# A change to a kernel

A Trainium2 kernel in raw Bass. Each change is traced through the code before it is run; then its result is given, and at the end why.

## The inputs

From the reference program:

~~~python
kernel_name = 'mk_adaln_ffn_d1_seqx_r8_3888e0'
~~~

The reference program's inputs, by name, type and shape:

~~~text
x: float32 [8, 128, 256]
cond_2048: float32 [8, 256]
L0_cond_Wq: float32 [128, 128]
L0_cond_Wk: float32 [128, 128]
L0_cond_Wv: float32 [128, 128]
L0_cond_b: float32 [1]
L0_ffn_w_gate: float32 [1024, 256]
L0_ffn_w_up: float32 [1024, 256]
L0_ffn_w_down: float32 [256, 1024]
L0_ffn_ln_weight: float32 [1024]
~~~

## The kernel

This version passes the check below. Parts that the changes do not touch are left out, as marked.

~~~python
import concourse.bass as bass
from concourse import mybir
from contextlib import ExitStack
B, C, T = 8, 128, 256
NH, DH = 16, 8
I = 1024
P = 128
NHP = NH // 2
QT = T // P
SPLITS = ((0, 0), (0, 1), (0, 2), (1, 0), (1, 1), (2, 0))
SLOTS = 8
MAX_ROWS = slice(5 * SLOTS + 6, 11 * SLOTS, SLOTS)
BIAS_ROWS = slice(5 * SLOTS + 7, 11 * SLOTS, SLOTS)
LOADS = 2 * len(SPLITS) + 2
SCALE = 1.0 / DH ** 0.5
NEG = 1.0e30
EPS = 1e-5
RMS_EPS = 1e-6
QMAX = 127.0
MAGIC = 12582912.0
GROUPS = (0, 1, 3, 5, B)
HEAD_COLS = 2 * (DH + 1)
PAIR_COLS = 2 * HEAD_COLS
BF16_ONES = 1.0019378662109375
LAG = 1
FIRST, LAST = -1, B
QK_SLOTS = {(-1, 2): 4, (-1, 3): 5, (-1, 7): 6, (0, 4): 7}
V_SLOTS = {(-1, 0): 3, (-1, 1): 4, (-1, 4): 5, (-1, 5): 6, (-1, 6): 7}
VALUES_AT = ((4, 5), (6,), (7,), (), (0,), (1,), (2,), (3,))
T_BANKS = 3
INTS_SLOT = (5, 3)
WEIGHT_SUM_SLOTS = {(-1, 4): (0,), (-1, 5): (1,), (-1, 7): (2,), (0, 0): (3,), (0, 5): (4,)}
LAST_SUM_SLOT = (0, 6)
WEIGHT_TOTAL_SLOT = (1, 1)
EARLY = (("qk", 1), ("v", 0), ("qk", 2), ("v", 1), ("v", 2), ("qk", 3))
AHEAD = 3
HIDDEN_T_AT = {3: (1,), 4: (2,), 5: (3,), 6: (4, 5), 7: (6,)}
KNOWN = B - 2
NP_RING = 8
RING = 4
def has(b):
    return 0 <= b < B
def steps(n):
    return range(8 if n < B else 4)
def extra_units(n, k):
    names = []
    if (n, k) in QK_SLOTS:
        names.append(("qk", QK_SLOTS[n, k]))
    if (n, k) in V_SLOTS:
        names.append(("v", V_SLOTS[n, k]))
    if k == 2 and has(n):
        names.append(("rows", 2 * n + 1))
    if k == INTS_SLOT[n == LAST] and has(n - 2):
        names.append(("ints", n - 2))
    if k == 4 and has(n - 1):
        names.append(("ypos", n - 1))
    if k == 6 and has(n + 1):
        names.append(("rows", 2 * n + 2))
    if k == 7 and has(n - 1):
        names.append(("ych", n - 1))
    if (n, k) == WEIGHT_TOTAL_SLOT:
        names.append(("total", 0))
    return names
def unit_numbers():
    order = list(EARLY)
    for n in range(FIRST, LAST + 1):
        for k in steps(n):
            pair = 8 * n + k - LAG
            ongoing = 0 <= pair < 8 * B
            halves = [("t", 2 * pair), ("t", 2 * pair + 1)] if ongoing else []
            if has(n + 1):
                order += halves[:1] + extra_units(n, k) + halves[1:]
            else:
                order += halves + extra_units(n, k)
    order += [("ypos", B - 1), ("ych", B - 1)]
    return {name: u for u, name in enumerate(order)}
def adaln_ffn_kernel(nc, x, cond, wqkT, wvT, att_b, wgT, wuT, wdT, ln_w, out):
    f32 = mybir.dt.float32
    bf16 = mybir.dt.bfloat16
    ALU = mybir.AluOpType
    ACT = mybir.ActivationFunctionType
    AX = mybir.AxisListType
    bias_scr = nc.dram_tensor("bias_scr", (B, 2, 3, T), bf16).ap()
    ctx = ExitStack()
    with ctx:
        def sb(name, shape, dt):
            return ctx.enter_context(nc.sbuf_tensor(name, shape, dt))
        def pb(name, shape, dt):
            return ctx.enter_context(nc.psum_tensor(name, shape, dt))
        def sem(name):
            return ctx.enter_context(nc.semaphore(name))
        x_sb = sb("x_sb", [P, B, T], f32)
        mask_bc = sb("mask_bc", [P, B, T], f32)
        mask8 = sb("mask8", [B, T], f32)
        b8 = sb("b8", [B, 1], f32)
        bias_t = sb("bias_t", [B, 4, T], f32)
        bias_parts = sb("bias_parts", [B, 1, 3, T], bf16)
        ones6 = sb("ones6", [6, 1, T], bf16)
        zeros6 = sb("zeros6", [6, 1, T], bf16)
        wqk_sb = sb("wqk_sb", [P, 2, C], f32)
        wv_sb = sb("wv_sb", [P, C], f32)
        idle_rows = sb("idle_rows", [P, 2 * T], bf16)
        ident_f = sb("ident_f", [P, P], f32)
        ident_b = sb("ident_b", [P, P], bf16)
        ones_f = sb("ones_f", [P, P], f32)
        qk_f = sb("qk_f", [P, 4, 2, T], f32)
        qk_r = sb("qk_r", [P, 2, T], f32)
        parts = sb("parts", [P, 2, 2, 3, T], bf16)
        k_st = [sb(f"k_st{r}", [P, NHP, T], bf16) for r in range(RING)]
        q_st = [sb(f"q_st{r}", [P, NHP, T], bf16) for r in range(RING)]
        v_pad = sb("v_pad", [P, B, QT, NHP, PAIR_COLS], f32)
        maxes = sb("maxes", [P, 2, 2, 16], f32)
        nm_t = sb("nm_t", [P, 2, 16], f32)
        nm_parts = sb("nm_parts", [P, QT, 2, 3, 4], bf16)
        nm_rows = sb("nm_rows", [24, 2, QT * P], bf16)
        probs = sb("probs", [P, NP_RING, 2, T], f32)
        y_raw = sb("y_raw", [P, 2, T], f32)
        y_rec = sb("y_rec", [P, 16, 2], f32)
        y_n = sb("y_n", [P, QT, C], f32)
        y_amax = sb("y_amax", [P, B], f32)
        y_step = sb("y_step", [P, B], f32)
        y_qs = sb("y_qs", [P, B], f32)
        y_m = sb("y_m", [P, T], f32)
# ... lines 124 to 128 left out
        w_sums = sb("w_sums", [P, 3], f32)
        w_mean = sb("w_mean", [P, 3], f32)
        w_inv = sb("w_inv", [P, 3], f32)
        ln_bc = sb("ln_bc", [P, I], f32)
        g_scale = sb("g_scale", [P, B], f32)
        g_half = sb("g_half", [P, B], f32)
        u_scale = sb("u_scale", [P, B], f32)
        u_sq = sb("u_sq", [P, B], f32)
# ... lines 137 to 196 left out
        yq_scale = sem("yq_scale")
        scales_ready = sem("scales_ready")
        gate_ready = sem("gate_ready")
        up_ready = sem("up_ready")
# ... lines 201 to 221 left out
        def t_bank(u):
            return t_ps[:, u % T_BANKS].rearrange("p e t -> p (e t)")
        down_ps = [y_ps, t_bank(2)]
        def freed(name):
            return unit_free[unit[name] % T_BANKS]
        def wait_taken(engine, name):
            engine.wait_ge(freed(name), unit[name] // T_BANKS + 1)
        def load_part(queue, b, side, part):
            stack = (q_st, k_st)[side][b % RING]
            for slot in range(len(SPLITS)):
                if SPLITS[slot][side] == part:
                    queue.dma_start(stack[slot::SLOTS], parts[:, b % 2, side, part, :]).then_inc(stack_in[b % RING], 16)
        def load_mask(queue, r):
            b0, b1 = GROUPS[r], GROUPS[r + 1]
            queue.dma_start(mask_bc[:, b0:b1, :].rearrange("p b t -> p (b t)"),
                         cond[b0:b1].rearrange("b t -> (b t)").partition_broadcast(P)).then_inc(mask_bc_in[r], 16)
        def load_weights(queue, q):
            m, half = divmod(q, 2)
            n_a = (1, 1, 4)[m]
            src = (wgT, wuT, wdT)[m].rearrange("(h a p) n -> h p a n", p=P, a=n_a)[half]
            queue.dma_start(w_f[:, m, 1024 * half:1024 * half + 1024].rearrange("p (a n) -> p a n", a=n_a), src)\
              .then_inc(w_in[q], 16)
        def load_high(queue, b, side):
            queue.wait_ge(hi_ready, b + 1)
            load_part(queue, b, side, 0)
        def load_low(queue, b, sides):
            for part in (1, 2):
                queue.wait_ge(parts_step, 3 * b + 1 + part)
                for side in sides:
                    load_part(queue, b, side, part)
        def slot_number(n, k):
            return 8 * (n - (B - 1)) + k
        block = ctx.enter_context(nc.Block())
        @block.sync
        def _(sp):
            def load_x(r):
                b0, b1 = GROUPS[r], GROUPS[r + 1]
                sp.dma_start(x_sb[:, b0:b1, :], x[b0:b1].rearrange("b c t -> c b t")).then_inc(x_in[r], 16)
            def load_rows(b):
                if b < RING:
                    sp.wait_ge(q_zeroed, b + 1)
                    sp.wait_ge(k_zeroed, b + 1)
                    sp.wait_ge(small_const, 2)
                    sp.dma_start(q_st[b % RING][BIAS_ROWS], ones6[:, :, :].to_broadcast([6, NHP, T]))\
                      .then_inc(stack_in[b % RING], 16)
                else:
                    sp.wait_ge(unit_ready, unit["t", 16 * (b - RING + 1) - 1] + 1)
                    sp.dma_start(q_st[b % RING][MAX_ROWS], zeros6[:, :, :].to_broadcast([6, NHP, T]))\
                      .then_inc(stack_in[b % RING], 16)
            def load_bias(b):
                if b == 0:
                    sp.wait_ge(bias_stored, 16)
                sp.dma_start(k_st[b % RING][BIAS_ROWS],
                             bias_scr[b].rearrange("i k t -> (i k) t").unsqueeze(1).to_broadcast([6, NHP, T]))\
                  .then_inc(stack_in[b % RING], 16)
            def load_max_rows(b, tau):
                g = 2 * b + tau
                wait_taken(sp, ("rows", g))
                sp.dma_start(q_st[b % RING][MAX_ROWS, 4 * tau:4 * tau + 4, :], nm_rows[:, g % 2, :])\
                  .then_inc(nm_in[g % 2], 16)
# ... lines 282 to 321 left out
        def _(pool):
# ... lines 323 to 383 left out
            def quantize_weights(step):
# ... lines 385 to 392 left out
                elif k == 1:
                    pool.wait_ge(w_rounded, m + 1)
                    pool.tensor_scalar(w_f[:, m, :], w_f[:, m, :], MAGIC + 1.0, MAGIC - 1.0, ALU.min, ALU.max)\
                        .then_inc(w_clipped, 1)
                else:
                    pool.wait_ge(w_clipped, m + 1)
                    pool.tensor_scalar(w_q[:, m, :], w_f[:, m, :], 1.0, -MAGIC, ALU.mult, ALU.add)\
# ... lines 400 to 414 left out
            def weight_low_half(b):
                pool.wait_ge(hid_done, 2 * b + 1)
                if b >= 3:
                    pool.wait_ge(hm_done, b - 2)
                pool.tensor_tensor(hw[:, b % 3, 0:512], hid[:, b % 2, 0, :], ln_bc[:, 0:512], ALU.mult)\
                    .then_inc(low_product, 1)
            def hidden_rms(b):
                c = slice(b, b + 1)
                pool.wait_ge(hms_done, b + 1)
                pool.tensor_tensor(h_rs[:, c], h_ms[:, c], half_neg[:, :], ALU.pow).then_inc(hs_pool, 1)
                pool.wait_ge(hs_pool, 2 * b + 1)
                pool.tensor_scalar(h_lim[:, c], h_ms[:, c], h_rs[:, c], u_eps[:, c], ALU.mult, ALU.mult)\
                    .then_inc(hs_pool, 1)
            def round_hidden(b):
                pool.wait_ge(step_done, 2 * b + 2)
                if b >= 3:
                    pool.wait_ge(hT_ready, 2 * b - 4)
                pool.tensor_scalar(h_m[:, b % 3, :], hw[:, b % 3, :], h_qs[:, b:b + 1], MAGIC, ALU.mult, ALU.add)\
                    .then_inc(hm_done, 1)
# ... lines 434 to 446 left out
        def _(act):
            def take(name):
                act.wait_ge(unit_ready, unit[name] + 1)
                return t_bank(unit[name])
            def exponentials(t):
                src = take(("t", t))
                if t >= NP_RING:
                    act.wait_ge(pv_done, (t - NP_RING) // 2 + 1)
                act.activation(probs[:, t % NP_RING].rearrange("p e t -> p (e t)"), src, ACT.Exp, scale=SCALE)\
                   .then_inc(freed(("t", t)), 1)
            def copy_qk(b):
                src = take(("qk", b))
                if b >= 4:
                    act.wait_ge(parts_step, 3 * (b - 4) + 1)
                act.activation(qk_f[:, b % 4].rearrange("p a t -> p (a t)"), src, ACT.Copy)\
                   .then_inc(freed(("qk", b)), 1)
            def place_values(b):
                src = take(("v", b))
                vv = src[:, 0:QT * C].rearrange("p (a s d) -> p a s d", s=2, d=DH)
                dst = v_pad[:, b].rearrange("p k a (s n) -> p (k a) s n", s=2)
                act.activation(dst[:, :, :, 0:DH], vv, ACT.Copy).then_inc(freed(("v", b)), 1)
            def copy_max_rows(g):
                src = take(("rows", g))
                if g >= 2:
                    act.wait_ge(nm_in[g % 2], 16 * (g // 2))
                act.activation(nm_rows[:, g % 2, :], src.bitcast(bf16)[0:24, 0:QT * P], ACT.Copy)\
                   .then_inc(freed(("rows", g)), 1)
            def quantize_y(b):
                act.wait_ge(yq_scale, 3 * b + 3)
                if b:
                    act.wait_ge(unit_ready, unit["ints", b - 1] + 1)
                src = take(("ych", b))
                act.activation(y_m[:, :], src[:, 0:T], ACT.Copy, bias=MAGIC, scale=y_qs[:, b:b + 1])\
                    .then_inc(freed(("ych", b)), 1)
            def copy_y_ints(b):
                src = take(("ints", b))
                act.activation(ffn_x[:, :, b, :], src[:, 0:T].rearrange("p (a c) -> p a c", a=QT), ACT.Copy, bias=-MAGIC)\
                    .then_inc(freed(("ints", b)), 1)
            def copy_y(b):
                act.wait_ge(pv_done, 8 * (b + 1))
                if b:
                    act.wait_ge(unit_ready, unit["ypos", b - 1] + 1)
                act.activation(y_raw[:, :, :].rearrange("p a t -> p (a t)"), y_ps[:, :], ACT.Copy)\
                    .then_inc(y_raw_ready, 1)
            def sum_weights(q):
                m, part = divmod(q, 2)
                act.wait_ge(w_in[q], 16)
                if q:
                    act.wait_ge(abs_done, q)
                act.activation(hid_sq[:, :], w_f[:, m, 1024 * part:1024 * part + 1024], ACT.Abs,
                               accum_out=w_abs[:, q:q + 1]).then_inc(abs_done, 1)
            act.dma_start(mask8[:, :], cond).then_inc(mask_in, 16)
            act.dma_start(b8[:, :], att_b.partition_broadcast(B)).then_inc(mask_in, 16)
            load_mask(act, 0)
            act.wait_ge(qk0_ready, 1)
            act.activation(qk_f[:, 0, 0, :], s_ps[:, 0, 0, 0, :], ACT.Copy).then_inc(q0_copied, 1)
            act.wait_ge(k_zeroed, 1)
            act.wait_ge(hi_ready, 1)
            load_part(act, 0, 1, 0)
            copy_qk(1)
            act.wait_ge(parts_step, 2)
            load_part(act, 0, 1, 1)
            act.wait_ge(parts_step, 3)
            load_part(act, 0, 1, 2)
            place_values(0)
            copy_qk(2)
            place_values(1)
            place_values(2)
            act.wait_ge(k_zeroed, 2)
            load_high(act, 1, 1)
            copy_qk(3)
            load_low(act, 1, (1,))
            for q in range(4):
                load_weights(act, q)
            def tanh_unit(u):
                b, f = divmod(u, 2)
                if u == 0:
                    act.wait_ge(scales_ready, 6)
                act.wait_ge(gate_ready, u + 1)
                if u >= 2:
                    act.wait_ge(hid_done, u - 1)
                act.activation(silu_g[:, f, :], s_ps[:, f, 0].rearrange("p a t -> p (a t)"), ACT.Tanh,
                               scale=g_half[:, b:b + 1]).then_inc(silu_done, 1)
            def silu_unit(u):
                b, f = divmod(u, 2)
                if b == KNOWN:
                    act.wait_ge(scales_ready, 12)
                act.wait_ge(gate_ready, u + 1)
                act.wait_ge(hid_done, u - 1)
                act.activation(silu_g[:, f, :], s_ps[:, f, 0].rearrange("p a t -> p (a t)"), ACT.Silu,
                               scale=g_scale[:, b:b + 1]).then_inc(silu_done, 1)
            def square_hidden(b):
                act.wait_ge(hid_done, 2 * b + 2)
                if b:
                    act.wait_ge(sq_done, b)
                act.activation(hid_sq[:, :], hid[:, b % 2].rearrange("p f n -> p (f n)"), ACT.Square,
                               accum_out=h_ssq[:, b:b + 1]).then_inc(sq_done, 1)
            def hidden_mean(b):
                act.wait_ge(sq_done, b + 1)
                act.activation(h_ms[:, b:b + 1], h_ssq[:, b:b + 1], ACT.Copy, bias=RMS_EPS, scale=u_sq[:, b:b + 1])\
                    .then_inc(hms_done, 1)
            def copy_last_ints():
                act.wait_ge(last_ints_ready, 1)
                act.activation(ffn_x[:, :, B - 1, :], t_bank(2)[:, 0:T].rearrange("p (a c) -> p a c", a=QT), ACT.Copy,
                               bias=-MAGIC).then_inc(last_ints_copied, 1)
            def copy_hidden_t(b, f):
                act.wait_ge(hT_ready, 2 * b + f + 1)
                if b >= 2 and f == 0:
                    act.wait_ge(down_ready, b - 1)
                act.activation(h_T[:, b % 2, 4 * f:4 * f + 4].rearrange("p a t -> p (a t)"), t_bank(f), ACT.Copy,
                               bias=-MAGIC).then_inc(hT_copied, 1)
            for n in range(FIRST, LAST + 1):
                for k in steps(n):
                    pair = 8 * n + k - LAG
                    ongoing = 0 <= pair < 8 * B
                    if k == 2 and has(n - 1):
                        copy_y(n - 1)
                    if k == 0 and has(n - 2):
                        quantize_y(n - 2)
                    if ongoing:
                        exponentials(2 * pair)
                    if ongoing and not has(n + 1):
                        exponentials(2 * pair + 1)
                    if (n, k) in QK_SLOTS:
                        copy_qk(QK_SLOTS[n, k])
                    if (n, k) in V_SLOTS:
                        place_values(V_SLOTS[n, k])
                    if k == 2 and has(n):
                        copy_max_rows(2 * n + 1)
                    if k == INTS_SLOT[n == LAST] and has(n - 2):
                        copy_y_ints(n - 2)
                    if k == 6 and has(n + 1):
                        copy_max_rows(2 * n + 2)
                    if (n, k) == WEIGHT_TOTAL_SLOT:
                        src = take(("total", 0))
                        act.activation(w_tot[:, :], src[:, 0:6], ACT.Copy).then_inc(freed(("total", 0)), 1)
                    if ongoing and has(n + 1):
                        exponentials(2 * pair + 1)
                    for q in WEIGHT_SUM_SLOTS.get((n, k), ()):
                        sum_weights(q)
                    s = slot_number(n, k)
                    if 0 < s and s % 2:
                        tanh_unit(s // 2)
                    if s in (5, 9):
                        square_hidden(s // 4 - 1)
                        hidden_mean(s // 4 - 1)
            def take_hidden_t(b):
                copy_hidden_t(b, 0)
                copy_hidden_t(b, 1)
            silu_unit(2 * AHEAD)
            square_hidden(AHEAD - 1)
            hidden_mean(AHEAD - 1)
            silu_unit(2 * AHEAD + 1)
            quantize_y(B - 1)
            for b in range(AHEAD, B):
                square_hidden(b)
                hidden_mean(b)
                if b == AHEAD:
                    take_hidden_t(0)
                if b == AHEAD + 1:
                    copy_last_ints()
                if b + 1 < B:
                    silu_unit(2 * b + 2)
                    silu_unit(2 * b + 3)
                for c in HIDDEN_T_AT[b]:
                    take_hidden_t(c)
            take_hidden_t(B - 1)
        @block.vector
        def _(dve):
            def clear_stacks(r):
                dve.memset(q_st[r][:, :, :].rearrange("p h t -> p (h t)").bitcast(f32), 0.0).then_inc(q_zeroed, 1)
                dve.memset(k_st[r][:, :, :].rearrange("p h t -> p (h t)").bitcast(f32), BF16_ONES).then_inc(k_zeroed, 1)
            clear_stacks(0)
            blocks = v_pad[:, :, :, :, :].rearrange("p b k a n -> p (b k a) n")
            dve.memset(blocks[:, :, DH + 1:HEAD_COLS], 0.0).then_inc(v_zeroed, 1)
            heads = v_pad[:, :, :, :, :].rearrange("p b k a (s n) -> p (b k a s) n", s=2)
            dve.memset(heads[:, :, DH:DH + 1], 1.0).then_inc(v_zeroed, 1)
            lot, qk = parts[:, 0], qk_f[:, 0]
            dve.wait_ge(qk0_ready, 2)
            dve.wait_ge(mask_bc_in[0], 16)
            dve.tensor_tensor(qk[:, 1, :], s_ps[:, 0, 1, 0, :], mask_bc[:, 0, :], ALU.mult).then_inc(k_masked, 1)
            dve.wait_ge(k_masked, 1)
            dve.wait_ge(q0_copied, 1)
            dve.tensor_copy(lot[:, :, 0, :], qk).then_inc(hi_ready, 1)
            dve.wait_ge(hi_ready, 1)
            dve.tensor_tensor(qk_r[:, :, :], qk, lot[:, :, 0, :], ALU.subtract).then_inc(parts_step, 1)
            dve.wait_ge(parts_step, 1)
            dve.tensor_copy(lot[:, :, 1, :], qk_r[:, :, :]).then_inc(parts_step, 1)
            dve.wait_ge(parts_step, 2)
            dve.tensor_tensor(lot[:, :, 2, :], qk_r[:, :, :], lot[:, :, 1, :], ALU.subtract).then_inc(parts_step, 1)
            for r in range(1, RING):
                clear_stacks(r)
            def sum_last_weights():
                dve.wait_ge(w_in[5], 16)
                dve.tensor_reduce(w_abs[:, 5:6], w_f[:, 2, 1024:2048], AX.X, ALU.add, apply_absolute_value=True)\
                   .then_inc(last_abs_done, 1)
            def mean_weights():
                wait_taken(dve, ("total", 0))
                dve.tensor_reduce(w_sums[:, :], w_tot[:, :].rearrange("p (m q) -> p m q", q=2), AX.X, ALU.add)\
                   .then_inc(wscale_step, 1)
                dve.wait_ge(wscale_step, 1)
                dve.tensor_scalar(w_mean[:, :], w_sums[:, :], 1.0 / (I * T), EPS, ALU.mult, ALU.max)\
                   .then_inc(wscale_step, 1)
                dve.wait_ge(wscale_step, 2)
                dve.reciprocal(w_inv[:, :], w_mean[:, :]).then_inc(wscale_step, 1)
            def normalize_y(b):
                u = unit["ypos", b]
                y = t_bank(u).rearrange("p (a n) -> p a n", n=32)[:, :, 0:2 * (DH + 1)]
                y = y.rearrange("p a (s n) -> p a s n", s=2)
                dve.wait_ge(unit_ready, u + 1)
                dve.reciprocal(y_rec[:, :, :].unsqueeze(3), y[:, :, :, DH:DH + 1]).then_inc(yn_step, 1)
                dve.wait_ge(yn_step, b + 1)
                if b:
                    dve.wait_ge(unit_ready, unit["ych", b - 1] + 1)
                dve.tensor_tensor(y_n[:, :, :].rearrange("p q (a s d) -> p (q a) s d", s=2, d=DH), y[:, :, :, 0:DH],
                                  y_rec[:, :, :].unsqueeze(3).to_broadcast([P, 16, 2, DH]), ALU.mult)\
                   .then_inc(freed(("ypos", b)), 1)
            def scale_y(b):
                u = unit["ych", b]
                dve.wait_ge(unit_ready, u + 1)
                dve.tensor_reduce(y_amax[:, b:b + 1], t_bank(u)[:, 0:T], AX.X, ALU.max,
                                  apply_absolute_value=True).then_inc(yq_scale, 1)
                dve.wait_ge(yq_scale, 3 * b + 1)
                dve.tensor_scalar(y_step[:, b:b + 1], y_amax[:, b:b + 1], EPS, 1.0 / QMAX, ALU.max, ALU.mult)\
                   .then_inc(yq_scale, 1)
                dve.wait_ge(yq_scale, 3 * b + 2)
                dve.reciprocal(y_qs[:, b:b + 1], y_step[:, b:b + 1]).then_inc(yq_scale, 1)
            def scale_tokens(g):
                c = slice(0, KNOWN) if g == 0 else slice(KNOWN, B)
                dve.tensor_scalar(g_scale[:, c], y_step[:, c], w_mean[:, 0:1], None, ALU.mult).then_inc(scales_ready, 1)
                dve.tensor_scalar(g_half[:, c], y_step[:, c], w_mean[:, 0:1], 0.5, ALU.mult, ALU.mult)\
                   .then_inc(scales_ready, 1)
                dve.tensor_scalar(u_scale[:, c], y_step[:, c], w_mean[:, 1:2], None, ALU.mult).then_inc(scales_ready, 1)
                dve.wait_ge(scales_ready, 6 * g + 3)
                dve.scalar_tensor_tensor(out=u_sq[:, c], in0=u_scale[:, c], scalar=1.0 / I, in1=u_scale[:, c],
                                         op0=ALU.mult, op1=ALU.mult).then_inc(scales_ready, 1)
                dve.tensor_scalar(u_down[:, c], u_scale[:, c], w_mean[:, 2:3], None, ALU.mult).then_inc(scales_ready, 1)
                dve.tensor_scalar(u_tmp[:, c], u_scale[:, c], 1.0 / EPS, None, ALU.mult).then_inc(u_tmp_done, 1)
                dve.wait_ge(u_tmp_done, g + 1)
                dve.reciprocal(u_eps[:, c], u_tmp[:, c]).then_inc(scales_ready, 1)
            def tanh_gate_times_up(u):
                b, f = divmod(u, 2)
                dve.wait_ge(silu_done, u + 1)
                dve.scalar_tensor_tensor(out=silu_g[:, f, :], in0=silu_g[:, f, :], scalar=1.0,
                                         in1=s_ps[:, f, 0].rearrange("p a t -> p (a t)"), op0=ALU.add, op1=ALU.mult)\
                   .then_inc(gated, 1)
                dve.wait_ge(gated, u + 1)
                dve.wait_ge(up_ready, u + 1)
                if b >= 2:
                    dve.wait_ge((low_product, high_product)[f], b - 1)
                    dve.wait_ge(sq_done, b - 1)
                dve.scalar_tensor_tensor(out=hid[:, b % 2, f, :], in0=silu_g[:, f, :], scalar=g_half[:, b:b + 1],
                                         in1=s_ps[:, f, 1].rearrange("p a t -> p (a t)"), op0=ALU.mult, op1=ALU.mult)\
                   .then_inc(hid_done, 1)
            def gate_times_up(u):
                b, f = divmod(u, 2)
                dve.wait_ge(silu_done, u + 1)
                dve.wait_ge(up_ready, u + 1)
                if b >= 2:
                    dve.wait_ge((low_product, high_product)[f], b - 1)
                    dve.wait_ge(sq_done, b - 1)
                dve.tensor_tensor(hid[:, b % 2, f, :], silu_g[:, f, :], s_ps[:, f, 1].rearrange("p a t -> p (a t)"),
                                  ALU.mult).then_inc(hid_done, 1)
            def weight_high_half(b):
                dve.wait_ge(hid_done, 2 * b + 2)
                if b == 0:
                    dve.wait_ge(ln_in, 16)
                if b >= 3:
                    dve.wait_ge(hm_done, b - 2)
                dve.tensor_tensor(hw[:, b % 3, 512:I], hid[:, b % 2, 1, :], ln_bc[:, 512:I], ALU.mult)\
                   .then_inc(high_product, 1)
            def hidden_maximum(b):
                dve.wait_ge(low_product, b + 1)
                dve.wait_ge(high_product, b + 1)
                dve.tensor_reduce(h_amax[:, b:b + 1], hw[:, b % 3, :], AX.X, ALU.max, apply_absolute_value=True)\
                   .then_inc(amax_done, 1)
            def hidden_steps(b):
                c = slice(b, b + 1)
                dve.wait_ge(hs_pool, 2 * b + 2)
                dve.wait_ge(amax_done, b + 1)
                dve.tensor_scalar(h_step[:, c], h_amax[:, c], h_lim[:, c], 1.0 / QMAX, ALU.max, ALU.mult)\
                   .then_inc(step_done, 1)
                dve.wait_ge(step_done, 2 * b + 1)
                dve.reciprocal(h_qs[:, c], h_step[:, c]).then_inc(step_done, 1)
                dve.tensor_scalar(h_os[:, c], h_step[:, c], h_rs[:, c], u_down[:, c], ALU.mult, ALU.mult)\
                   .then_inc(os_done, 1)
            def round_last_hidden():
                b = B - 1
                dve.wait_ge(step_done, 2 * b + 2)
                dve.wait_ge(hT_ready, 2 * b - 4)
                for f in range(2):
                    cols = slice(512 * f, 512 * f + 512)
                    dve.tensor_scalar(h_m[:, b % 3, cols], hw[:, b % 3, cols], h_qs[:, b:b + 1], MAGIC,
                                      ALU.mult, ALU.add).then_inc(last_hm_done, 1)
            def add_residual(b):
                dve.wait_ge(down_ready, b + 1)
                dve.wait_ge(os_done, b + 1)
                if b >= 2:
                    dve.wait_ge(out_done[b % 2], 16 * (b // 2))
                dve.scalar_tensor_tensor(out=o_sb[:, b % 2, :], in0=down_ps[b % 2][:, 0:T], scalar=h_os[:, b:b + 1],
                                         in1=x_sb[:, b, :], op0=ALU.mult, op1=ALU.add).then_inc(o_ready, 1)
            for n in range(FIRST, LAST + 1):
                for k in steps(n):
                    if (n, k) == LAST_SUM_SLOT:
                        sum_last_weights()
                    if (n, k) == (1, 2):
                        mean_weights()
                    if k == 4 and has(n - 1):
                        normalize_y(n - 1)
                    if k == 7 and has(n - 1):
                        scale_y(n - 1)
                    if has(n + 1):
                        b = n + 1
                        c = 8 * b + k
                        v, qt = divmod(k, 2)
                        tau, s = divmod(v, 2)
                        dve.wait_ge(s_ready, c + 1)
                        if b >= 2 and k % 4 == 0:
                            dve.wait_ge(nm_step, 5 * (2 * (b - 2) + tau) + 5)
                        dst = maxes[:, b % 2, tau, 8 * qt:8 * qt + 8].rearrange("p (i s e) -> p i s e", s=2, e=2)
                        dve.tensor_reduce(dst[:, :, s, :], s_ps[:, c % 2], AX.X, ALU.max).then_inc(s_maxed, 1)
                    s = slot_number(n, k)
                    if s == 0:
                        scale_tokens(0)
                    if 0 < s and s % 2:
                        u = s // 2
                        tanh_gate_times_up(u)
                        if u % 2:
                            weight_high_half(u // 2)
                        if u == 4:
                            hidden_steps(0)
                        if u in (2, 4):
                            hidden_maximum(u // 2 - 1)
                        if u == 5:
                            hidden_steps(1)
            normalize_y(B - 1)
            hidden_maximum(AHEAD - 1)
            for b in range(AHEAD, B):
                gate_times_up(2 * b)
                if b == AHEAD:
                    scale_y(B - 1)
                if has(b - 4):
                    add_residual(b - 4)
                hidden_steps(b - 1)
                gate_times_up(2 * b + 1)
                weight_high_half(b)
                if b == AHEAD:
                    scale_tokens(1)
                hidden_maximum(b)
            add_residual(B - 4)
            hidden_steps(B - 1)
            round_last_hidden()
            for b in range(B - 3, B):
                add_residual(b)
        @block.tensor
        def _(pe):
            def give(name):
                u = unit[name]
                if u >= T_BANKS:
                    pe.wait_ge(unit_free[u % T_BANKS], u // T_BANKS)
                return t_bank(u)
            def add_weight_sums():
                dst = give(("total", 0))
                pe.wait_ge(small_const, 4)
                pe.wait_ge(abs_done, 5)
                pe.wait_ge(last_abs_done, 1)
                pe.matmul(dst[:, 0:6], ones_f[:, :], w_abs[:, :], start=True, stop=True).then_inc(unit_ready, 1)
            def project_qk(b):
                dst = give(("qk", b))
                if b in GROUPS:
                    pe.wait_ge(x_in[GROUPS.index(b)], 16)
                for side in range(2):
                    last = pe.matmul(dst[:, side * T:side * T + T], wqk_sb[:, side, :], x_sb[:, b, :],
                                     start=True, stop=True)
                last.then_inc(unit_ready, 1)
            def project_v(b):
                dst = give(("v", b))
                if b == 0:
                    pe.wait_ge(wv_in, 16)
                for kt in range(QT):
                    last = pe.matmul(dst[:, kt * C:kt * C + C], x_sb[:, b, kt * P:kt * P + P], wv_sb[:, :],
                                     start=True, stop=True)
                last.then_inc(unit_ready, 1)
            def scores(b, k, i, e):
                v, qt = divmod(k, 2)
                c = 8 * b + k
                if i == 0 and e == 0:
                    if k == 0:
                        pe.wait_ge(stack_in[b % RING], 16 * LOADS * (b // RING + 1))
                    if c >= 2:
                        pe.wait_ge(s_maxed, c - 1)
                hp = 2 * v + e
                rows = slice(64 * i, 64 * i + 64)
                mm = pe.matmul(s_ps[:, c % 2, i, e, :], q_st[b % RING][rows, hp, qt * P:qt * P + P],
                               k_st[b % RING][rows, hp, :], start=True, stop=True)
                if i == 1 and e == 1:
                    mm.then_inc(s_ready, 1)
            def scores_t(pair, i, e):
                b, w = divmod(pair, 8)
                v, kt = divmod(w, 2)
                t = 2 * pair + 1 - i
                hp = 2 * v + e
                if w % 4 == 0 and i == 1 and e == 0:
                    g = 2 * b + v // 2
                    pe.wait_ge(nm_in[g % 2], 16 * (g // 2 + 1))
                u = unit["t", t]
                if e == 0:
                    pe.wait_ge(unit_free[u % T_BANKS], u // T_BANKS)
                rows = slice(64 * i, 64 * i + 64)
                mm = pe.matmul(t_ps[:, u % T_BANKS, e, :], k_st[b % RING][rows, hp, kt * P:kt * P + P],
                               q_st[b % RING][rows, hp, :], start=True, stop=True)
                if e == 1:
                    mm.then_inc(unit_ready, 1)
            def values(pair):
                b, w = divmod(pair, 8)
                v, kt = divmod(w, 2)
                tau, s = divmod(v, 2)
                for i in range(2):
                    wait_taken(pe, ("t", 2 * pair + i))
                if pair == 0:
                    pe.wait_ge(v_zeroed, 2)
                if w == 0 and b:
                    pe.wait_ge(y_raw_ready, b)
                for e in range(2):
                    for i in range(2):
                        j = 2 * i + e
                        a = 4 * tau + 2 * i + e
                        last = pe.matmul(y_ps[32 * j:32 * j + HEAD_COLS, tau * T:tau * T + T],
                                         v_pad[:, b, kt, a, (DH + 1) * s:(DH + 1) * s + HEAD_COLS],
                                         probs[:, (2 * pair + 1 - i) % NP_RING, e, :],
                                         start=(s == 0 and kt == 0), stop=(s == 1 and kt == 1))
                last.then_inc(pv_done, 1)
            def transpose_maxes(g):
                dst = give(("rows", g)).bitcast(bf16)
                pe.wait_ge(ident_ready, 4)
                pe.wait_ge(nm_step, 5 * g + 5)
                for qt in range(QT):
                    last = pe.transpose(dst[0:24, qt * P:qt * P + P],
                                        nm_parts[:, qt].rearrange("p i k h -> p (i k h)"), ident_b[:, :])
                last.then_inc(unit_ready, 1)
            def y_to_positions(b):
                dst = give(("ypos", b))
                pe.wait_ge(y_raw_ready, b + 1)
                for qt in range(QT):
                    for tau in range(2):
                        a = 2 * qt + tau
                        last = pe.transpose(dst[:, a * P:a * P + P], y_raw[:, tau, qt * P:qt * P + P], ident_f[:, :])
                last.then_inc(unit_ready, 1)
            def y_to_channels(b):
                dst = give(("ych", b))
                wait_taken(pe, ("ypos", b))
                for qt in range(QT):
                    last = pe.transpose(dst[:, qt * P:qt * P + P], y_n[:, qt, :], ident_f[:, :])
                last.then_inc(unit_ready, 1)
            def y_ints_to_positions(b):
                dst = give(("ints", b))
                wait_taken(pe, ("ych", b))
                for tt in range(QT):
                    last = pe.transpose(dst[:, tt * P:tt * P + P], y_m[:, tt * P:tt * P + P], ident_f[:, :])
                last.then_inc(unit_ready, 1)
            def keep_array_busy(times):
                for _ in range(times):
                    pe.matmul(y_ps[:, :], idle_rows[:, 0:P], idle_rows[:, :],
                              start=True, stop=True)
# ... lines 911 to 927 left out
            def gate(u):
                b, f = divmod(u, 2)
                if u == 0:
                    pe.wait_ge(w_ready, 2)
                    pe.wait_ge(s_maxed, 8 * B)
                if b < B - 1:
                    wait_taken(pe, ("ints", b))
                else:
                    pe.wait_ge(last_ints_copied, 1)
                if u >= 2:
                    pe.wait_ge(hid_done, u - 1)
                times_weights(u, 0).then_inc(gate_ready, 1)
            def up(u):
                times_weights(u, 1).then_inc(up_ready, 1)
            def times_weights(u, m):
                b, f = divmod(u, 2)
                for a in range(QT):
                    last = pe.matmul(s_ps[:, f, m].rearrange("p a t -> p (a t)"), ffn_x[:, a, b, :],
                                     w_q[:, m, a * I + 512 * f:a * I + 512 * f + 512],
                                     start=(a == 0), stop=(a == QT - 1))
                return last
            def gate_and_up(u):
                gate(u)
                up(u)
            def transpose_hidden(b, f):
                if b < B - 1:
                    pe.wait_ge(hm_done, b + 1)
                else:
                    pe.wait_ge(last_hm_done, f + 1)
                if b == 0:
                    pe.wait_ge(unit_free[f], len(range(f, len(unit), T_BANKS)))
                if b:
                    pe.wait_ge(hT_copied, 2 * b + f - 1)
                for c in range(4):
                    last = pe.transpose(t_bank(f)[:, c * P:c * P + P],
                                        h_m[:, b % 3, 512 * f + c * P:512 * f + c * P + P], ident_f[:, :])
                last.then_inc(hT_ready, 1)
            def last_ints_to_positions():
                pe.wait_ge(unit_free[2], len(range(2, len(unit), T_BANKS)))
                for tt in range(QT):
                    last = pe.transpose(t_bank(2)[:, tt * P:tt * P + P], y_m[:, tt * P:tt * P + P], ident_f[:, :])
                last.then_inc(last_ints_ready, 1)
            def down(b):
                pe.wait_ge(hT_copied, 2 * b + 2)
                if b == 0:
                    pe.wait_ge(w_ready, 3)
                    pe.wait_ge(y_raw_ready, B)
                if b == 1:
                    pe.wait_ge(last_ints_copied, 1)
                if b >= 2:
                    pe.wait_ge(o_ready, b - 1)
                for c in range(8):
                    last = pe.matmul(down_ps[b % 2][:, 0:T], h_T[:, b % 2, c, :], w_q[:, 2, c * T:c * T + T],
                                     start=(c == 0), stop=(c == 7))
                last.then_inc(down_ready, 1)
            def due_values(n, k):
                b = n - (k < 3)
                for w in VALUES_AT[k]:
                    if has(b):
                        values(8 * b + w)
            for n in range(FIRST, LAST + 1):
                for k in steps(n):
                    pair = 8 * n + k - LAG
                    ongoing = 0 <= pair < 8 * B
                    together = ongoing and has(n + 1)
                    if has(n + 1):
                        due_values(n, k)
                    for e in range(2):
                        if has(n + 1):
                            scores(n + 1, k, 0, e)
                            if not together:
                                scores(n + 1, k, 1, e)
                        if ongoing:
                            scores_t(pair, 1, e)
                            if not together:
                                scores_t(pair, 0, e)
                    if (n, k) in QK_SLOTS:
                        project_qk(QK_SLOTS[n, k])
                    if (n, k) in V_SLOTS:
                        project_v(V_SLOTS[n, k])
                    if k == 2 and has(n):
                        transpose_maxes(2 * n + 1)
                    if k == INTS_SLOT[n == LAST] and has(n - 2):
                        y_ints_to_positions(n - 2)
                    if k == 4 and has(n - 1):
                        y_to_positions(n - 1)
                    if k == 6 and has(n + 1):
                        transpose_maxes(2 * n + 2)
                    if k == 7 and has(n - 1):
                        y_to_channels(n - 1)
                    if (n, k) == WEIGHT_TOTAL_SLOT:
                        add_weight_sums()
                    if not has(n + 1):
                        due_values(n, k)
                    if n < 0 and k in (0, 6):
                        keep_array_busy(2)
                    for e in range(2):
                        if together:
                            scores(n + 1, k, 1, e)
                            scores_t(pair, 0, e)
                    s = slot_number(n, k)
                    if s >= 0 and s % 2 == 0:
                        gate(s // 2)
                    if s >= 0 and s % 2:
                        up(s // 2)
            gate_and_up(2 * AHEAD)
            y_to_positions(B - 1)
            gate_and_up(2 * AHEAD + 1)
            for b in range(AHEAD, B):
                if b == AHEAD:
                    y_to_channels(B - 1)
                if b == AHEAD:
                    transpose_hidden(0, 0)
                    transpose_hidden(0, 1)
                if b == AHEAD + 1:
                    last_ints_to_positions()
                if b + 1 < B:
                    gate_and_up(2 * b + 2)
                    gate_and_up(2 * b + 3)
                for c in HIDDEN_T_AT[b]:
                    down(c - 1)
                    transpose_hidden(c, 0)
                    transpose_hidden(c, 1)
            down(B - 2)
            transpose_hidden(B - 1, 0)
            transpose_hidden(B - 1, 1)
            down(B - 1)
_INS = ["x", "cond", "wqkT", "wvT", "att_b", "wgT", "wuT", "wdT", "ln_w"]
def kernel(x, cond_2048, L0_cond_Wq, L0_cond_Wk, L0_cond_Wv, L0_cond_b, L0_ffn_w_gate, L0_ffn_w_up,
           L0_ffn_w_down, L0_ffn_ln_weight):
    import numpy as np
    import concourse.bacc as bacc
    from concourse.bass_utils import run_bass_kernel_spmd as run
    def by_row_order(w):
        w = np.asarray(w).reshape(2, 2, 2, 2, DH, C)
        return np.ascontiguousarray(w.transpose(5, 1, 4, 0, 3, 2).reshape(C, C))
    def t(w):
        return np.ascontiguousarray(np.asarray(w).T)
    wqkT = np.concatenate([by_row_order(L0_cond_Wq), by_row_order(L0_cond_Wk)], axis=1)
    given = [np.ascontiguousarray(x), np.ascontiguousarray(cond_2048), wqkT, t(L0_cond_Wv), np.ascontiguousarray(L0_cond_b), t(L0_ffn_w_gate),
             t(L0_ffn_w_up), t(L0_ffn_w_down), np.ascontiguousarray(L0_ffn_ln_weight)]
    nc = bacc.Bacc("TRN2", target_bir_lowering=False, num_devices=1)
    arrays, args = {}, []
    for name, a in zip(_INS, given):
        arrays["in_" + name] = a
        args.append(nc.dram_tensor("in_" + name, a.shape, mybir.dt.from_np(a.dtype), kind="ExternalInput").ap())
    out = nc.dram_tensor("out_0", (B, C, T), mybir.dt.float32, kind="ExternalOutput").ap()
    adaln_ffn_kernel(nc, *args, out)
    return run(nc, [arrays], core_ids=[0]).results[0]["out_0"]
~~~

## The check

Each version is built for the chip and then run in the instruction-level simulator with its race detector on. The run must end, and the outputs must be finite and agree with the reference within bounds. A version can fail by a data race, a semaphore race, a deadlock, NaN or inf, wrong values, a read of memory that it has not written, or a refusal by the build. The simulator fills memory that was never written with NaN and refuses most reads of bytes that still belong to an earlier tile.

## Change 1, to the kernel above

~~~diff
--- before.py
+++ after.py
@@ -34,6 +34,7 @@
 WEIGHT_TOTAL_SLOT = (1, 1)
 EARLY = (("qk", 1), ("v", 0), ("qk", 2), ("v", 1), ("v", 2), ("qk", 3))
 AHEAD = 3
+TANH_UNITS = 4
 HIDDEN_T_AT = {3: (1,), 4: (2,), 5: (3,), 6: (4, 5), 7: (6,)}
 KNOWN = B - 2
 NP_RING = 8
@@ -530,7 +531,7 @@
             def silu_unit(u):
                 b, f = divmod(u, 2)
                 if b == KNOWN:
-                    act.wait_ge(scales_ready, 12)
+                    act.wait_ge(scales_ready, 11)
                 act.wait_ge(gate_ready, u + 1)
                 act.wait_ge(hid_done, u - 1)
                 act.activation(silu_g[:, f, :], s_ps[:, f, 0].rearrange("p a t -> p (a t)"), ACT.Silu,
@@ -585,8 +586,10 @@
                     for q in WEIGHT_SUM_SLOTS.get((n, k), ()):
                         sum_weights(q)
                     s = slot_number(n, k)
-                    if 0 < s and s % 2:
+                    if 0 < s and s % 2 and s // 2 < TANH_UNITS:
                         tanh_unit(s // 2)
+                    if 0 < s and s % 2 and s // 2 >= TANH_UNITS:
+                        silu_unit(s // 2)
                     if s in (5, 9):
                         square_hidden(s // 4 - 1)
                         hidden_mean(s // 4 - 1)
@@ -599,8 +602,9 @@
             silu_unit(2 * AHEAD + 1)
             quantize_y(B - 1)
             for b in range(AHEAD, B):
-                square_hidden(b)
-                hidden_mean(b)
+                if b < B - 1:
+                    square_hidden(b)
+                    hidden_mean(b)
                 if b == AHEAD:
                     take_hidden_t(0)
                 if b == AHEAD + 1:
@@ -610,6 +614,9 @@
                     silu_unit(2 * b + 3)
                 for c in HIDDEN_T_AT[b]:
                     take_hidden_t(c)
+                    if c == B - 4:
+                        square_hidden(B - 1)
+                        hidden_mean(B - 1)
             take_hidden_t(B - 1)
         @block.vector
         def _(dve):
@@ -674,10 +681,11 @@
             def scale_tokens(g):
                 c = slice(0, KNOWN) if g == 0 else slice(KNOWN, B)
                 dve.tensor_scalar(g_scale[:, c], y_step[:, c], w_mean[:, 0:1], None, ALU.mult).then_inc(scales_ready, 1)
-                dve.tensor_scalar(g_half[:, c], y_step[:, c], w_mean[:, 0:1], 0.5, ALU.mult, ALU.mult)\
-                   .then_inc(scales_ready, 1)
+                if g == 0:
+                    dve.tensor_scalar(g_half[:, c], y_step[:, c], w_mean[:, 0:1], 0.5, ALU.mult, ALU.mult)\
+                       .then_inc(scales_ready, 1)
                 dve.tensor_scalar(u_scale[:, c], y_step[:, c], w_mean[:, 1:2], None, ALU.mult).then_inc(scales_ready, 1)
-                dve.wait_ge(scales_ready, 6 * g + 3)
+                dve.wait_ge(scales_ready, (3, 8)[g])
                 dve.scalar_tensor_tensor(out=u_sq[:, c], in0=u_scale[:, c], scalar=1.0 / I, in1=u_scale[:, c],
                                          op0=ALU.mult, op1=ALU.mult).then_inc(scales_ready, 1)
                 dve.tensor_scalar(u_down[:, c], u_scale[:, c], w_mean[:, 2:3], None, ALU.mult).then_inc(scales_ready, 1)
@@ -770,7 +778,10 @@
                         scale_tokens(0)
                     if 0 < s and s % 2:
                         u = s // 2
-                        tanh_gate_times_up(u)
+                        if u < TANH_UNITS:
+                            tanh_gate_times_up(u)
+                        else:
+                            gate_times_up(u)
                         if u % 2:
                             weight_high_half(u // 2)
                         if u == 4:
@@ -785,13 +796,13 @@
                 gate_times_up(2 * b)
                 if b == AHEAD:
                     scale_y(B - 1)
-                if has(b - 4):
-                    add_residual(b - 4)
                 hidden_steps(b - 1)
                 gate_times_up(2 * b + 1)
                 weight_high_half(b)
                 if b == AHEAD:
                     scale_tokens(1)
+                if has(b - 4):
+                    add_residual(b - 4)
                 hidden_maximum(b)
             add_residual(B - 4)
             hidden_steps(B - 1)
@@ -1045,11 +1056,11 @@
                     gate_and_up(2 * b + 2)
                     gate_and_up(2 * b + 3)
                 for c in HIDDEN_T_AT[b]:
+                    transpose_hidden(c, 0)
                     down(c - 1)
-                    transpose_hidden(c, 0)
                     transpose_hidden(c, 1)
+            transpose_hidden(B - 1, 0)
             down(B - 2)
-            transpose_hidden(B - 1, 0)
             transpose_hidden(B - 1, 1)
             down(B - 1)
 _INS = ["x", "cond", "wqkT", "wvT", "att_b", "wgT", "wuT", "wdT", "ln_w"]
~~~

### Trace

1. Hunks in order.
- New constant `TANH_UNITS = 4`.
- `silu_unit` waits for `scales_ready` 11 instead of 12 when `b == KNOWN` (6).
- Scalar slot loop: odd s with s//2 below 4 uses `tanh_unit`, units 4 and 5 use `silu_unit`. Touches `silu_g`, `g_scale`, `s_ps[:, f, 0]`.
- Scalar tail: `square_hidden(7)` and `hidden_mean(7)` leave the top of b=7 and follow `take_hidden_t(4)` (`c == B - 4`). Touches `hid_sq`, `sq_done`, `hms_done`.
- `scale_tokens`: `g_half` is written only for g=0, and the inner wait becomes (3, 8)[g].
- Vector slot loop: units 4 and 5 use `gate_times_up`.
- Vector tail: `add_residual(b-4)` moves behind `weight_high_half(b)` and `scale_tokens(1)`.
- Tensor tail: `transpose_hidden(c, 0)` goes before `down(c-1)`, and `transpose_hidden(7, 0)` before `down(6)`.

2. Do the `scales_ready` counts still add up? For g=0: g_scale 1, g_half 2, u_scale 3, wait 3, u_sq 4, u_down 5, u_eps 6. `tanh_unit(0)` waits for 6. For g=1: g_scale 7, u_scale 8, wait 8, u_sq 9, u_down 10, u_eps 11. The wait for 8 covers `u_scale`, which `u_sq` and the two following operations read. 11 is the final total, so `silu_unit(12)` needs every increment. A remaining wait for 12 would hang; none is printed.

3. Does anything read `g_half[:, 6:8]`, now never written? Its printed readers are `tanh_unit` and `tanh_gate_times_up`, called for u=0..3, so b=0,1. Both lie inside slice(0, 6). No unwritten bytes are read.

4. Who covers `u_sq`, `u_down` and `u_eps` for columns 6 and 7? Scalar issues `silu_unit(12)` in b=5, with its wait for 11, before `hidden_mean(6)`. `hidden_rms(6)` waits `hms_done` 7 and Vector's `hidden_steps(6)` waits `hs_pool` 14, so both inherit that wait. Column 7 comes later.

5. Units 4 and 5 by hand. s=9: `silu_unit(4)` waits gate_ready 5 and hid_done 3, so unit 2 has left `silu_g[:, 0]`. b=2 is not KNOWN, but `scales_ready` 6 was met at unit 0 and `g_scale` columns 0..5 exist. Vector's `gate_times_up(4)` waits silu_done 5, up_ready 5, low_product 1, sq_done 1. sq_done 1 comes from `square_hidden(0)` at s=5, ahead on Scalar. s=11: `silu_unit(5)` waits hid_done 4; Vector waits silu_done 6, up_ready 6, high_product 1. `hidden_steps(1)` wants `hs_pool` 4, from `hidden_mean(1)` at s=9, which needs hid_done 4. No loop.

6. Values: the tanh form is (tanh(g/2)+1) × gate integers × g_half × up integers, i.e. silu(g) × up integers. The new form is Silu(g_scale × gate integers) × up integers. The same scaling remains for `u_sq`. `gated` is no longer raised by units 4 and 5, and only `tanh_gate_times_up` for u≤3 is seen waiting on it.

7. PSUM for these units: `s_ps[:, f, m]` is 2×256 fp32 = 2048 bytes, one bank. Scalar reads bank (f,0) while `up` writes (f,1). `gate(6)` waits hid_done 5, which follows silu_done 5. No two engines meet in a bank.

8. Can `transpose_hidden(c, 0)` first overwrite bank 0 too early? It waits `hT_copied` 2c-1: for c=1 that is 1, copy (0,0); for c=4 it is 7, copy (3,0); for b=7 it is 13, copy (6,0). Each was the last reader of `t_bank(0)`. The transposes keep their mutual order, so `hT_ready` numbering is unchanged. `down(c-1)` waits hT_copied 2c and writes `y_ps` or `t_bank(2)`, never banks 0 or 1. Scalar's copy (c,0) writes `h_T[:, c%2]` after down_ready c-1, meaning `down(c-2)` finished; `down(c-1)` reads the other slot.

9. Does that order deadlock? `down(0)` now stands behind hm_done 2, which needs `hidden_steps(1)` in the slot loop. `add_residual(0)` in Vector b=4 follows g8 and g9, and Tensor reaches `down(0)` after gate(9), which needs hid_done 8 from b=3. `down(1)` is behind hm_done 3 (`hidden_steps(2)`, Vector b=3) and precedes `add_residual(1)` in b=5. `down(2)` needs o_ready 1 (b=4), hm_done 4 (`hidden_steps(3)`, b=4) and hT_copied 6. `add_residual(2)` in b=6 then runs. `down(3)` needs hm_done 5 (`hidden_steps(4)`, b=5), hT_copied 8 and o_ready 2 (b=5); `add_residual(3)` waits for it in b=7. All run forward.

10. Does the late `square_hidden(7)` close a cycle? Scalar b=6: square 6, mean 6, silu 14, silu 15, take 4, square 7, mean 7, take 5. Take 4 needs hT_ready 10 and down_ready 3. `transpose_hidden(4, 1)` follows `down(3)`; both are available by step 9. Square 7 needs hid_done 16, Vector's g15 in b=7; before it stand g14 (silu 14 precedes take 4) and `hidden_steps(6)` (mean 6 is earlier). No dependence returns to square 7.

11. Pool's order of calls is left out (lines 434 to 446). The printed `weight_low_half(7)` waits hm_done 5, which Pool itself raises in `round_hidden(4)`, so that rounding stands before the low half of 7. Take 4 needs only rounding 4, so `hidden_rms(7)` placed after that low half cannot block it.

12. The end. Vector: add 3, max 7, add 4, `hidden_steps(7)`, last rounding, adds 5, 6, 7. `add_residual(4)` needs `down(4)`: hT_copied 10 (take 4), o_ready 3. `hidden_steps(7)` needs hs_pool 16 from mean 7, clear of Tensor's tail. `transpose_hidden(7, 0)` needs last_hm_done 1 and hT_copied 13; copy (6,0) needs down_ready 5. `down(6)` behind it needs hT_copied 14 and o_ready 5, which add 4 gave before the last rounding. `down(7)` needs o_ready 6 from add 5, whose `down(5)` precedes it. It drains.

13. Reuse in the moved operations: `down(b)` overwrites its bank only after o_ready b-1, and `add_residual` keeps its down_ready, os_done and out_done waits. `square_hidden(7)` reads `hid[:, 1]`, which no later unit rewrites; `hid_sq` is guarded by sq_done 7. `h_m` slot 1 is rewritten for b=7 after hT_ready 10, both transposes of token block 4.

14. No fault follows from the printed lines. The riskiest new access is `transpose_hidden(c, 0)` writing bank 0 ahead of `down(c-1)`, closed by `pe.wait_ge(hT_copied, 2 * b + f - 1)`. Leftover risk is an unseen Pool order or an unseen wait on a changed count. The forecast is a pass.

Verdict before the run: it passes the check (chance of passing: 90 in 100).

### Result

The version passed the check.

## Why change 1 passed

A near version deadlocked:

~~~text
DeadlockException: Deadlock detected!
simulate(): machine quiescent with 17 timeline(s) still parked — deadlock:
  Core 0: DVE waits for an instruction of its own.
  Core 0: DVE is stuck at I-1694 (TensorScalarPtr, kernel.py:689): scales_ready (Sem157) is 8 and must be >= 9. DVE I-1694 (TensorScalarPtr, kernel.py:689) would add 1, but DVE is stuck at it; 2 more instructions would add to it.
  Core 0: SP is stuck at I-246 (DMACopy, kernel.py:319): o_ready (Sem179) is 0 and must be >= 1. DVE I-1723 (TensorScalarPtr, kernel.py:754) would add 1, but comes 19 instructions after I-1694, w
~~~

From that version to this one:

~~~diff
--- before.py
+++ after.py
@@ -686,5 +686,5 @@
                        .then_inc(scales_ready, 1)
                 dve.tensor_scalar(u_scale[:, c], y_step[:, c], w_mean[:, 1:2], None, ALU.mult).then_inc(scales_ready, 1)
-                dve.wait_ge(scales_ready, 6 * g + 3)
+                dve.wait_ge(scales_ready, (3, 8)[g])
                 dve.scalar_tensor_tensor(out=u_sq[:, c], in0=u_scale[:, c], scalar=1.0 / I, in1=u_scale[:, c],
                                          op0=ALU.mult, op1=ALU.mult).then_inc(scales_ready, 1)
~~~

The place most easily broken is the inner wait of `scale_tokens(1)`. The change drops the `g_half` increment for g=1, so the second call adds five, not six. Six increments come from g=0; before the inner wait `g_scale` makes 7 and `u_scale` makes 8. The line `dve.wait_ge(scales_ready, (3, 8)[g])` matches exactly that, and still covers `u_scale`, which `u_sq`, `u_down` and `u_tmp` read.

The near version kept `dve.wait_ge(scales_ready, 6 * g + 3)`, which asks for 9 at g=1. The message shows it: `scales_ready (Sem157) is 8 and must be >= 9`, with DVE stuck at I-1694, itself the next instruction that would add 1, and two more adders behind it. Those three are `u_sq`, `u_down` and `u_eps`, giving the total of 11 that `silu_unit` awaits with `act.wait_ge(scales_ready, 11)`. SP's stall on `o_ready` follows from it: I-1723, its adder, comes 19 instructions after I-1694.

The deciding rule comes from the code and is confirmed by the message: a wait's count must reach the increment of the producer that it covers, and must not exceed the increments that can happen before it. The dropped `g_half` columns 6 and 7 are read by none of the printed code, since `TANH_UNITS = 4` keeps its readers to units 0 to 3.

The trace in hindsight. The forecast was right. Step 2 decided it: 6 + 2 = 8 before the inner wait, 11 in total, as the near version's message confirms. Recounted: units 4 and 5 fall at s=9 and s=11; `hT_copied` thresholds 1, 7 and 13 name copies (0,0), (3,0) and (6,0); `down(4)` needs `hT_copied` 10 and `o_ready` 3. Step 11 rests on Pool's call order, which is left out, and infers part of it from the printed `hm_done` wait. The result settles that doubt, and the one about an unseen wait on a changed count, for the simulator only; a chip run is not run.

To carry over. When a change removes an operation that increments a shared semaphore, recount every later wait on it, those inside the same function on the same engine included, against the increments issued before each wait.
